# A change to a kernel

A Trainium2 kernel in Tile for eight cores. Each change is traced through the code before it is run; then its result is given, and at the end why.

## The kernel

This version passes the check below. Parts that the changes do not touch are left out, as marked.

~~~python
import numpy as np
import ml_dtypes
import concourse.bass as bass
import concourse.tile as tile
from concourse import mybir
from concourse.libnrt import PhysicalAddress, get_dma_mask_from_physical, logical_to_physical_core_id
F32 = mybir.dt.float32
BF16 = mybir.dt.bfloat16
FP16 = mybir.dt.float16
AF = mybir.ActivationFunctionType
OP = mybir.AluOpType
AX = mybir.AxisListType
NCORES = 8
T = 512
C = 256
FF = 1024
NE = 8
CAP = 96
SL = NE * CAP
ST = CAP + 1
BIG = 1.0e30
def input_shard_spec():
    return {}
def _tables():
    tab = np.zeros((NCORES, 24), np.float32)
    for c in range(NCORES):
        for r in range(NCORES):
            tab[c, r] = 512.0 * (c - 1 - r) if r < c else 0.0
            tab[c, 8 + r] = 0.0 if r < c else -BIG
        m = 1.0 if c > 0 else 0.0
        tab[c, 16] = m
        tab[c, 17] = (m - 1.0) * BIG
    cf = np.zeros((128, 513 + 32 + 32 + 8 + 32), np.float32)
    cf[:, 0:513] = np.arange(513, dtype=np.float32)[None]
    cf[:, 513:545] = np.tile(np.arange(8, dtype=np.float32) * ST, 4)[None]
    cf[:, 545:577] = np.tile(8.0 - np.arange(8, dtype=np.float32), 4)[None]
# ... lines 37 to 45 left out
    ch = np.zeros((128, SL + 256), np.float16)
# ... lines 47 to 50 left out
def kernel(tc, ins, outs):
    nc = tc.nc
    ET = mybir.EngineType
    FB_ENG = (ET.Activation, ET.PE, ET.DVE, ET.SP, ET.Pool)
    SKIP = "a count of 512 tokens"
    nc.scalar.preload_act_table_set("natural_log_exp_and_others")
    I = {k.replace("L0_", "").replace("attn_", ""): v[tuple(slice(None) for _ in v.shape)] for k, v in ins.items()}
# ... lines 58 to 60 left out
    V, S, G, PE = nc.vector, nc.scalar, nc.gpsimd, nc.tensor
    SYNC = mybir.DependencyInfo(mybir.DependencyClass.Sync, mybir.DependencyReason.DATA)
    NOSYNC = mybir.DependencyInfo(mybir.DependencyClass.NoSync, mybir.DependencyReason.DATA)
# ... lines 64 to 68 left out
    d_ch = nc.inline_tensor(chn, name="chn")
    pid = nc.sync.partition_id()
    from contextlib import ExitStack
    with ExitStack() as es:
        cst = es.enter_context(tc.sbuf_pool(name="cst", bufs=1))
        wts = es.enter_context(tc.sbuf_pool(name="wts", bufs=1))
        act = es.enter_context(tc.sbuf_pool(name="act", bufs=1))
        es1 = ExitStack()
        p1 = es1.enter_context(tc.sbuf_pool(name="p1", bufs=1))
        esA = ExitStack()
        raww = esA.enter_context(tc.sbuf_pool(name="raww", bufs=1))
        def t(shape, dt=F32, name=None, pool=cst, **k):
            return pool.tile(shape, dt, name=name, **k)
        xb = t([128, 4, C], BF16, "xb")
        nc.sync.dma_start(out=xb[:], in_=xin[bass.ds(pid * T, T), :].rearrange("(i p) c -> p i c", p=128))
        prA = t([5, C], BF16, "prA")
        prB = t([6, C], BF16, "prB")
        for n, k in enumerate(["att_mix_k", "att_mix_v", "ln1_g", "ln1_b", "att_mix_r"]):
            nc.gpsimd.dma_start(out=prA[n:n + 1, :], in_=I[k].flatten().unsqueeze(0))
        raw = {}
        cb = t([128, 386], BF16, "cb")
        nc.scalar.dma_start(out=cb[:], in_=d_cb[:])
        for n in ["Wk", "Wv", "Wr"]:
# ... lines 92 to 96 left out
        idb, trib, oneb, anti = cb[:, 0:128], cb[:, 128:256], cb[:, 256:384], cb[0:2, 384:386]
        tab = t([128, 24], F32, "tab")
        nc.sync.dma_start(out=tab[:], in_=d_tab[bass.ds(pid, 1), :].squeeze(0).partition_broadcast(128))
        for n, k in enumerate(["time_decay", "time_first", "ln2_g", "ln2_b", "ffn_mix_k", "ffn_mix_r"]):
            nc.gpsimd.dma_start(out=prB[n:n + 1, :], in_=I[k].flatten().unsqueeze(0))
# ... lines 102 to 105 left out
        for n in ["Wo", "Wr_ffn"]:
            raw[n] = t([128, 2, C], BF16, "raw" + n, raww)
            nc.sync.dma_start(out=raw[n][:], in_=I[n].rearrange("(h p) c -> p h c", p=128))
        raw["Wk_ffn"] = t([128, 8, C], BF16, "rawWkf", p1)
        nc.sync.dma_start(out=raw["Wk_ffn"][:], in_=I["Wk_ffn"].rearrange("(h p) c -> p h c", p=128))
        raw["Wv_ffn"] = t([128, 2, FF], BF16, "rawWvf", p1)
        nc.sync.dma_start(out=raw["Wv_ffn"][:], in_=I["Wv_ffn"].rearrange("(h p) c -> p h c", p=128))
        wg = t([128, 2, NE], BF16, "wg")
        nc.sync.dma_start(out=wg[:], in_=I["ffn_Wg"].rearrange("(h p) e -> p h e", p=128))
        ch = t([128, SL + 256], FP16, "ch")
        nc.sync.dma_start(out=ch[:], in_=d_ch[:])
# ... lines 117 to 122 left out
        def loadw(e, pool, after=None):
            a = t([128, 2, FF], BF16, f"w1_{e}", pool)
            b = t([128, 2, FF], BF16, f"w2_{e}", pool)
            c = t([128, 8, C], BF16, f"w3_{e}", pool)
            s1 = I["ffn_w1s"] if e == 0 else I["ffn_W1"][e - 1]
            s2 = I["ffn_w2s"] if e == 0 else I["ffn_W2"][e - 1]
            s3 = I["ffn_w3s"] if e == 0 else I["ffn_W3"][e - 1]
            for d in (nc.sync.dma_start(out=a[:], in_=s1.rearrange("(h p) f -> p h f", p=128)),
                      nc.sync.dma_start(out=b[:], in_=s2.rearrange("(h p) f -> p h f", p=128)),
                      nc.sync.dma_start(out=c[:], in_=s3.rearrange("(h p) c -> p h c", p=128))):
                if after is not None:
                    tc.add_manual_dep(d.ins, after.ins.name, SYNC, reason="the exchange goes first")
            w1.append(a); w2.append(b); w3.append(c)
        for e in range(2):
            loadw(e, wts)
        neghalf = t([128, 8], F32, "neghalf")
        V.memset(neghalf[:], -0.5)
        epsc = t([128, 4], F32, "epsc")
# ... lines 141 to 143 left out
        x0 = t([128, 4, C], F32, "x0", p1)
        x0h = t([1, C], F32, "x0h", p1)
        x1 = t([128, 4, C], F32, "x1", p1)
        x1h = t([1, C], F32, "x1h", p1)
        with es1:
# ... lines 149 to 151 left out
            warm = t([128, 512], BF16, "warm", wk)
            V.memset(warm[:], 0.0)
            wps = ps1.tile([128, 512], F32, name="wps", tag="pj", bufs=4)
            def keep_warm(n, after=None):
                for _ in range(n):
                    m = PE.matmul(wps[:], lhsT=warm[:, 0:128], rhs=warm[:], start=True, stop=True, skip_group_check=True)
                    if after is not None:
                        tc.add_manual_dep(m.ins, after.ins.name, SYNC, reason="keeps the PE clock up")
# ... lines 160 to 163 left out
            def P(n, h):
                return prm[:, h, n:n + 1]
            def params(src, n0, n):
                p = ps1.tile([128, 512], BF16, name="pp_ps", tag="tr", bufs=3)
                for h in range(2):
                    PE.transpose(p[:, h * 16:h * 16 + n], src[:, h * 128:(h + 1) * 128], idb[0:n, 0:n])
                V.tensor_copy(prm[:, :, n0:n0 + n], p[:, 0:32].rearrange("p (h n) -> p h n", h=2)[:, :, 0:n])
                V.tensor_scalar(omx[:, :, n0:n0 + n], prm[:, :, n0:n0 + n], -1.0, 1.0, OP.mult, OP.add)
            WA, WB = {}, {}
            def transw(n, eng=None):
                p = ps1.tile([128, 2, C], BF16, name="wtp", tag="tr", bufs=3)
                for cc in range(2):
                    for dd in range(2):
                        PE.transpose(p[:, cc, dd * 128:(dd + 1) * 128], raw[n][:, dd, cc * 128:(cc + 1) * 128], idb)
                w = t([128, 2, C], BF16, "T" + n, p1)
                if eng is V:
                    V.tensor_copy(w[:], p[:])
                else:
                    S.copy(w[:], p[:])
                return w
            def mixw(w, n, mixn):
                a = t([128, 2, C], BF16, "A" + n, p1)
                b = t([128, 2, C], BF16, "B" + n, p1)
                for cc in range(2):
                    V.tensor_scalar(a[:, cc, :], w[:, cc, :], prm[:, cc, mixn:mixn + 1], None, OP.mult)
                    V.tensor_scalar(b[:, cc, :], w[:, cc, :], omx[:, cc, mixn:mixn + 1], None, OP.mult)
                return a, b
            TW = {n: transw(n) for n in ("Wk", "Wv")}
# ... lines 192 to 208 left out
            params(prA, 0, 5)
# ... lines 210 to 216 left out
            tails = ps1.tile([128, 16], F32, name="tails", tag="tail")
            for h in range(2):
                p = ps1.tile([128, 512], BF16, name="xnTp", tag="tr", bufs=3)
# ... lines 220 to 232 left out
            params(prB, TD, 6)
# ... lines 234 to 238 left out
            V.tensor_scalar(u60[:], prm[:, :, TF], -1.0, 40.0, OP.mult, OP.add)
# ... lines 240 to 242 left out
            def proj(n, h, tcol):
                p = ps1.tile([128, 512], F32, name="pj", tag="pj", bufs=4)
                ds_ = slice(h * 128, (h + 1) * 128)
                k = 0
                for W, off in ((WA[n], 2), (WB[n], 1)):
                    for cc in range(2):
                        PE.matmul(p[:], lhsT=W[:, cc, ds_], rhs=xnT[:, cc, off:off + 512], start=k == 0, stop=k == 3)
                        k += 1
                k = 0
                for W, off in ((WA[n], 1), (WB[n], 0)):
                    for cc in range(2):
                        PE.matmul(tails[:, tcol:tcol + 1], lhsT=W[:, cc, ds_], rhs=xnT[:, cc, off:off + 1], start=k == 0, stop=k == 3, skip_group_check=True)
                        k += 1
                return p
# ... lines 257 to 267 left out
            V.memset(ppS[:, :, 0:1], -BIG)
            V.memset(abS[:, :, :, 0:1], 0.0)
            st6 = t([128, 6], F32, "st6", wk)
            d0s = []
            for h in range(2):
                w = wdec[:, h:h + 1]
                V.tensor_tensor_scan(ppS[:, h, 1:513], w.to_broadcast([128, 512]), kS[:, h, 0:512], -BIG, OP.add, OP.max)
                d0 = t([128, 513], F32, "d0", tmp)
                V.tensor_tensor(d0[:], kS[:, h, :], ppS[:, h, :], OP.subtract)
                m1 = t([128, 513], F32, "m1", tmp)
                m2 = t([128, 513], F32, "m2", tmp)
                ek = t([128, 513], BF16, "ek", tmp)
                S.activation(m1[:, 0:512], d0[:, 0:512], AF.Relu, scale=-1.0, bias=w)
                S.activation(ek[:, 0:512], m1[:, 0:512], AF.Exp, scale=-1.0)
                S.activation(m2[:, 0:512], d0[:, 0:512], AF.Relu, bias=ewp[:, h:h + 1])
                S.activation(m2[:, 0:512], m2[:, 0:512], AF.Exp, scale=-1.0)
                d0s.append((d0, m1, m2, ek, t([128, 513], BF16, "ekv", tmp)))
            for h in range(2):
                d0, m1, m2, ek, ekv = d0s[h]
                V.tensor_tensor(ekv[:, 0:512], ek[:, 0:512], vS[:, h, 0:512], OP.mult)
                V.tensor_tensor_scan(bbS[:, h, 1:513], m2[:, 0:512], ek[:, 0:512], 0.0, OP.mult, OP.add)
                V.tensor_tensor_scan(aaS[:, h, 1:513], m2[:, 0:512], ekv[:, 0:512], 0.0, OP.mult, OP.add)
# ... lines 290 to 292 left out
            stp = ps1.tile([6, 128], F32, name="stp", tag="tail")
# ... lines 294 to 299 left out
            WA["Wr"], WB["Wr"] = mixw(transw("Wr", V), "Wr", MR)
            wj = t([128, 2, 513], F32, "wj", wk)
            wco = t([128, 2, 8], F32, "wco", wk)
            for h in range(2):
                G.tensor_scalar(wj[:, h, :], iotaj, wdec[:, h:h + 1], None, OP.mult)
                V.scalar_tensor_tensor(wco[:, h, :], tab[:, 0:8], wdec[:, h:h + 1], tab[:, 8:16], OP.mult, OP.add)
            for i in range(4):
# ... lines 307 to 310 left out
                G.tensor_scalar(x0[:, i, :], xb[:, i, :], mv[:, i, 0:1], rs0[:, i:i + 1], OP.subtract, OP.mult)
# ... lines 312 to 316 left out
            yl, qs, sr = [], [], []
            for h in range(2):
                d0, m3, ld, ed, num = d0s[h]
                V.tensor_scalar(m3[:], d0[:], u60[:, h:h + 1], None, OP.min)
                S.activation(ed[:], m3[:], AF.Exp, bias=P(TF, h))
# ... lines 322 to 325 left out
                S.activation(ld[:], den[:], AF.Ln)
                rd = den
                S.activation(rd[:], ld[:], AF.Exp, scale=-1.0)
                q = d0
                G.tensor_tensor(q[:], wj[:, h, :], ld[:], OP.add)
# ... lines 331 to 334 left out
                y_ = t([128, 513], BF16, "yl", tmp)
                V.tensor_tensor(y_[:], num[:], rd[:], OP.mult)
                yl.append(y_); qs.append(q); sr.append(s_)
            WoT = transw("Wo", V)
            WA["Wr_ffn"], WB["Wr_ffn"] = mixw(transw("Wr_ffn", V), "Wr_ffn", FR)
            wgs = ps1.tile([128, NE], F32, name="wgs", tag="tail")
# ... lines 341 to 345 left out
            evT = ps1.tile([128, 8, 6], F32, name="evT", tag="tail")
# ... lines 347 to 349 left out
            Et = t([128, 2, 8], F32, "Et", wk)
            got = V.tensor_tensor(Et[:], ev4[:, 2], wco[:], OP.add)
# ... lines 352 to 355 left out
            for h in range(2):
                V.tensor_scalar(qs[h][:], qs[h][:], Pm[:, h:h + 1], 43.0, OP.subtract, OP.min)
            V.tensor_tensor(Et[:], Et[:], Pm[:].unsqueeze(2).to_broadcast([128, 2, 8]), OP.subtract)
            S.activation(Et[:], Et[:], AF.Exp)
            GAB = t([128, 2, 2, 8], F32, "GAB", wk)
            for s in range(2):
                V.tensor_tensor(GAB[:, s], ev4[:, s], Et[:], OP.mult)
            AB0 = t([128, 2, 2], F32, "AB0", wk)
            V.tensor_reduce(AB0[:], GAB[:], axis=AX.X, op=OP.add)
            rw = t([128, 2, 513], BF16, "rw", p1)
            tts = []
            for h in range(2):
                te = d0s[h][3]
                S.activation(te[:], qs[h][:], AF.Exp)
                tts.append(te)
            for h in range(2):
                S.activation(qs[h][:], tts[h][:], AF.Ln, bias=AB0[:, 1, h:h + 1])
            for h in range(2):
                V.tensor_tensor(yl[h][:], yl[h][:], tts[h][:], OP.mult)
                V.tensor_scalar(yl[h][:], yl[h][:], AB0[:, 0, h:h + 1], None, OP.add)
                V.tensor_tensor(yl[h][:], yl[h][:], sr[h][:], OP.mult)
                g_ = d0s[h][4]
                S.activation(g_[:], qs[h][:], AF.Exp, scale=-1.0)
                V.tensor_tensor(rw[:, h, :], yl[h][:], g_[:], OP.mult)
# ... lines 380 to 391 left out
            for i in (0, 1, -1, 2, 3):
                n = 1 if i < 0 else 128
                p = ps1.tile([n, C], F32, name="ao", tag="pj", bufs=4)
                js = slice(0, 1) if i < 0 else slice(1 + i * 128, 1 + (i + 1) * 128)
                for d in range(2):
                    PE.matmul(p[:], lhsT=rw[:, d, js], rhs=WoT[:, d, :], start=d == 0, stop=d == 1)
                xo = x1h[:] if i < 0 else x1[:, i, :]
                xi = x0h[:] if i < 0 else x0[:, i, :]
                V.tensor_tensor(xo, xi, p[:], OP.add)
# ... lines 401 to 405 left out
                if i >= 0:
                    V.scalar_tensor_tensor(nb2[:, k:k + 1], mv2[:, k, 0:1], -1.0, rs2[:, k:k + 1], OP.mult, OP.mult)
                    pl_after.append(S.activation(xn2[:, i, :], x1[:, i, :], AF.Identity, bias=nb2[:, k:k + 1], scale=rs2[:, k:k + 1]))
                else:
                    V.tensor_scalar(xn2h[:], x1h[:], mv2[0:1, 4, 0:1], rs2[0:1, 4:5], OP.subtract, OP.mult)
            WkfT = t([128, 2, FF], BF16, "WkfT", p1)
            WvfT = t([128, 8, C], BF16, "WvfT", p1)
            for cc_ in range(2):
                for g in range(2):
                    p = ps1.tile([128, 512], BF16, name="wtp2", tag="tr", bufs=3)
# ... lines 416 to 418 left out
            for g in range(4):
                p = ps1.tile([128, 2, C], BF16, name="wtp3", tag="tr", bufs=3)
# ... lines 421 to 424 left out
            pl = S.preload_act_table_set("gelu_and_others")
            for x_ in pl_after:
                tc.add_manual_dep(pl.ins, x_.ins.name, NOSYNC, reason="table order")
# ... lines 428 to 430 left out
            for h in range(2):
                p = ps1.tile([128, 514], BF16, name="x2p", tag="tr", bufs=3)
# ... lines 433 to 436 left out
                if h == 0:
                    S.activation(x2T[:, h, 1:513], p[:, 2:514], AF.Identity, bias=P(BN2, h), scale=P(GN2, h))
                    S.activation(x2T[:, h, 0:1], p[:, 0:1], AF.Identity, bias=P(BN2, h), scale=P(GN2, h))
                else:
                    V.tensor_scalar(x2T[:, h, 1:513], p[:, 2:514], P(GN2, h), P(BN2, h), OP.mult, OP.add)
                    V.tensor_scalar(x2T[:, h, 0:1], p[:, 0:1], P(GN2, h), P(BN2, h), OP.mult, OP.add)
# ... lines 443 to 448 left out
            for f in range(8):
                p = ps1.tile([128, 512], F32, name="kf", tag="pj", bufs=4)
# ... lines 451 to 455 left out
            ths = []
            for i in range(4):
                p = ps1.tile([128, C], F32, name="rr", tag="tr", bufs=3)
# ... lines 459 to 464 left out
                S.activation(th[:], p[:], AF.Tanh, scale=0.5)
                ths.append(th)
            x2 = t([128, 4, C], F32, "x2", wk)
# ... lines 468 to 471 left out
            X = t([128, 4, C], F32, "X", act)
            hi = t([128, 4, C], BF16, "hi", act)
            hiT = t([128, 2, 512], BF16, "hiT", act)
            XT = t([128, 2, 512], F32, "XT", wk)
            lg = ps1.tile([128, 4, NE], F32, name="lg", tag="tail")
            def norm(src, k):
                V.bn_stats(st3[:, k, :], src)
                V.bn_aggr(mv3[:, k, :], st3[:, k, :])
                G.tensor_scalar(rs3[:, k:k + 1], mv3[:, k, 1:2], 1e-5, None, OP.add)
                G.tensor_tensor(rs3[:, k:k + 1], rs3[:, k:k + 1], neghalf[:, 0:1], OP.pow)
                G.tensor_scalar(nb3[:, k:k + 1], mv3[:, k, 0:1], -1.0, None, OP.mult)
                G.tensor_tensor(nb3[:, k:k + 1], nb3[:, k:k + 1], rs3[:, k:k + 1], OP.mult)
            kvps = []
            for i in range(4):
                p2 = ps1.tile([128, C], F32, name="kvp", tag="pj", bufs=4)
                for f in range(8):
                    PE.matmul(p2[:], lhsT=kfT[:, f, i * 128:(i + 1) * 128], rhs=WvfT[:, f, :], start=f == 0, stop=f == 7)
                kvps.append(p2)
            for i in range(4):
                p2, th = kvps[i], ths[i]
                V.scalar_tensor_tensor(th[:], th[:], 1.0, p2[:], OP.add, OP.mult)
                V.scalar_tensor_tensor(x2[:, i, :], th[:], 0.5, x1[:, i, :], OP.mult, OP.add)
                norm(x2[:, i, :], i)
                S.activation(x2[:, i, :], x2[:, i, :], AF.Identity, bias=nb3[:, i:i + 1], scale=rs3[:, i:i + 1])
                V.tensor_tensor(X[:, i, :], x2[:, i, :], xb[:, i, :], OP.add)
                px = ps1.tile([128, 2, 128], F32, name="xtp", tag="tr", bufs=3)
# ... lines 498 to 503 left out
                S.activation(hi[:, i, :], X[:, i, :], AF.Identity, bias=nb3[:, 4 + i:5 + i], scale=rs3[:, 4 + i:5 + i])
                ph = ps1.tile([128, 2, 128], BF16, name="hlp", tag="tr", bufs=3)
                for h in range(2):
                    PE.transpose(ph[:, h, :], hi[:, i, h * 128:(h + 1) * 128], idb)
                V.tensor_copy(hiT[:, :, i * 128:(i + 1) * 128], ph[:])
# ... lines 509 to 516 left out
            cum = ps1.tile([128, 5, NE], F32, name="cum", tag="tail")
# ... lines 518 to 528 left out
        with ExitStack() as es2:
# ... lines 530 to 534 left out
            yps = [ps2.tile([128, 2, C], F32, name=f"y{i}") for i in range(2)]
            def yt(i):
                return yps[i // 2][:, i % 2, :]
            hs_ = t([128, 8, 512], BF16, "hsh", mo)
            for f in range(8):
                p1 = ps2.tile([128, 512], F32, name="h1", tag="h", bufs=4)
                p2 = ps2.tile([128, 512], F32, name="h2", tag="h", bufs=4)
# ... lines 542 to 547 left out
            def dense_overflow(ev):
# ... lines 549 to 552 left out
                for f in range(8):
                    p1 = ps2.tile([128, 512], F32, name="o1", tag="h", bufs=4)
                    p2 = ps2.tile([128, 512], F32, name="o2", tag="h", bufs=4)
# ... lines 556 to 571 left out
            srp = ps2.tile([128, 512], F32, name="srp", tag="ms")
# ... lines 573 to 575 left out
            PT = t([128, NE, 512], BF16, "PT", mo)
# ... lines 577 to 579 left out
            HSL = SL // 2
            for h in range(2):
                for z in range(2):
                    p = ps2.tile([128, HSL], F32, name="gp", tag="h", bufs=4)
# ... lines 584 to 593 left out
            for e in range(NE):
# ... lines 595 to 598 left out
                for g in range(2):
                    p1 = ps2.tile([128, 4, CAP], F32, name="e1", tag="h", bufs=4)
                    p2 = ps2.tile([128, 4, CAP], F32, name="e2", tag="h", bufs=4)
# ... lines 602 to 607 left out
                    S.activation(g1[:], p1[:], AF.Gelu)
                    V.tensor_tensor(he[:, g * 4:(g + 1) * 4, :], g1[:], p2[:], OP.mult)
                p = ps2.tile([128, C], F32, name="yep", tag="ms")
# ... lines 611 to 625 left out
            S.preload_act_table_set("natural_log_exp_and_others")
            fin = t([128, 4, C], BF16, "fin", mo)
            orr = out.rearrange("(r i p) c -> p r i c", r=8, p=128)
            for i in range(4):
# ... lines 630 to 634 left out
                V.scalar_tensor_tensor(nb[:], mv5[:, i, 0:1], -1.0, rs5[:, i:i + 1], OP.mult, OP.mult)
# ... lines 636 to 651 left out
~~~

## The check

Each version is built for the chip and then run in the instruction-level simulator with its race detector on. The run must end, and the outputs must be finite and agree with the reference within bounds. A version can fail by a data race, a semaphore race, a deadlock, NaN or inf, wrong values, a read of memory that it has not written, or a refusal by the build. The simulator fills memory that was never written with NaN and refuses most reads of bytes that still belong to an earlier tile. Tile gives a tile its slot at its first write; tiles of one tag take their slots in the order in which the code first writes them, while other ready work may be reordered; a deadlock over slots is found when the kernel is built. The race detector takes semaphore waits and drains, with what follows from them, as order. Queue order serves between TensorE's matmuls and transposes, except in the row-tile case below; on another engine it does not order a compute instruction's write after an earlier compute instruction's read, whatever the distance. It also counts as data races, when nothing orders them, two engines on one PSUM bank and 32-partition quadrant, reads included; two matmuls from different row tiles of one tiling mode into one bank and quadrant; and two Pool instructions in which different Q7 cores both read or both write the same 16 partitions, the cores being counted from each operand's start partition. A wait on an engine's compute instruction covers its earlier compute instructions. Most reads of SBUF or PSUM bytes last written under another tensor's name are refused, padding included.

## Change 1, to the kernel above

~~~diff
--- before.py
+++ after.py
@@ -26,7 +26,7 @@
     for c in range(NCORES):
         for r in range(NCORES):
             tab[c, r] = 512.0 * (c - 1 - r) if r < c else 0.0
-            tab[c, 8 + r] = 0.0 if r < c else -BIG
+            tab[c, 8 + r] = 0.0 if r < c else -2.0 * BIG
         m = 1.0 if c > 0 else 0.0
         tab[c, 16] = m
         tab[c, 17] = (m - 1.0) * BIG
@@ -81,14 +81,14 @@
             return pool.tile(shape, dt, name=name, **k)
         xb = t([128, 4, C], BF16, "xb")
         nc.sync.dma_start(out=xb[:], in_=xin[bass.ds(pid * T, T), :].rearrange("(i p) c -> p i c", p=128))
-        prA = t([5, C], BF16, "prA")
-        prB = t([6, C], BF16, "prB")
-        for n, k in enumerate(["att_mix_k", "att_mix_v", "ln1_g", "ln1_b", "att_mix_r"]):
-            nc.gpsimd.dma_start(out=prA[n:n + 1, :], in_=I[k].flatten().unsqueeze(0))
+        prA = t([7, C], BF16, "prA")
+        prB = t([4, C], BF16, "prB")
+        for n, k in enumerate(["att_mix_k", "att_mix_v", "ln1_g", "ln1_b", "att_mix_r", "time_decay", "time_first"]):
+            (nc.gpsimd if n < 5 else nc.scalar).dma_start(out=prA[n:n + 1, :], in_=I[k].flatten().unsqueeze(0))
         raw = {}
         cb = t([128, 386], BF16, "cb")
         nc.scalar.dma_start(out=cb[:], in_=d_cb[:])
-        for n in ["Wk", "Wv", "Wr"]:
+        for n in ["Wk", "Wv"]:
             raw[n] = t([128, 2, C], BF16, "raw" + n, raww)
             nc.scalar.dma_start(out=raw[n][:], in_=I[n].rearrange("(h p) c -> p h c", p=128))
         xh = t([2, C], BF16, "xh")
@@ -97,23 +97,12 @@
         idb, trib, oneb, anti = cb[:, 0:128], cb[:, 128:256], cb[:, 256:384], cb[0:2, 384:386]
         tab = t([128, 24], F32, "tab")
         nc.sync.dma_start(out=tab[:], in_=d_tab[bass.ds(pid, 1), :].squeeze(0).partition_broadcast(128))
-        for n, k in enumerate(["time_decay", "time_first", "ln2_g", "ln2_b", "ffn_mix_k", "ffn_mix_r"]):
-            nc.gpsimd.dma_start(out=prB[n:n + 1, :], in_=I[k].flatten().unsqueeze(0))
         idf = t([128, 128], F32, "idf")
         nc.sync.dma_start(out=idf[:], in_=d_idf[:])
         cf = t([128, 617], F32, "cf")
         nc.sync.dma_start(out=cf[:], in_=d_cf[:])
-        for n in ["Wo", "Wr_ffn"]:
-            raw[n] = t([128, 2, C], BF16, "raw" + n, raww)
-            nc.sync.dma_start(out=raw[n][:], in_=I[n].rearrange("(h p) c -> p h c", p=128))
-        raw["Wk_ffn"] = t([128, 8, C], BF16, "rawWkf", p1)
-        nc.sync.dma_start(out=raw["Wk_ffn"][:], in_=I["Wk_ffn"].rearrange("(h p) c -> p h c", p=128))
-        raw["Wv_ffn"] = t([128, 2, FF], BF16, "rawWvf", p1)
-        nc.sync.dma_start(out=raw["Wv_ffn"][:], in_=I["Wv_ffn"].rearrange("(h p) c -> p h c", p=128))
+        ch = t([128, SL + 256], FP16, "ch")
         wg = t([128, 2, NE], BF16, "wg")
-        nc.sync.dma_start(out=wg[:], in_=I["ffn_Wg"].rearrange("(h p) e -> p h e", p=128))
-        ch = t([128, SL + 256], FP16, "ch")
-        nc.sync.dma_start(out=ch[:], in_=d_ch[:])
         iotaj = cf[:, 0:513]
         ectab, wt8, slotid, ovid = cf[:, 513:545], cf[:, 545:577], cf[:, 577:585], cf[:, 585:593]
         iotaS, idh, oneh = ch[:, 0:SL], ch[:, SL:SL + 128], ch[:, SL + 128:SL + 256]
@@ -133,10 +122,6 @@
                 if after is not None:
                     tc.add_manual_dep(d.ins, after.ins.name, SYNC, reason="the exchange goes first")
             w1.append(a); w2.append(b); w3.append(c)
-        for e in range(2):
-            loadw(e, wts)
-        neghalf = t([128, 8], F32, "neghalf")
-        V.memset(neghalf[:], -0.5)
         epsc = t([128, 4], F32, "epsc")
         V.memset(epsc[:, 0:1], 1e-5)
         V.memset(epsc[:, 1:2], 1e-10)
@@ -144,14 +129,15 @@
         x0 = t([128, 4, C], F32, "x0", p1)
         x0h = t([1, C], F32, "x0h", p1)
         x1 = t([128, 4, C], F32, "x1", p1)
-        x1h = t([1, C], F32, "x1h", p1)
+        x0hh = t([1, C], BF16, "x0hh", p1)
+        x0hl = t([1, C], BF16, "x0hl", p1)
         with es1:
             ps1 = es1.enter_context(tc.psum_pool(name="ps1", bufs=1))
             wk = esA.enter_context(tc.sbuf_pool(name="wk", bufs=1))
             tmp = esA.enter_context(tc.sbuf_pool(name="tmp", bufs=2))
-            warm = t([128, 512], BF16, "warm", wk)
+            warm = t([128, 512], BF16, "warm")
             V.memset(warm[:], 0.0)
-            wps = ps1.tile([128, 512], F32, name="wps", tag="pj", bufs=4)
+            wps = ps1.tile([128, 512], F32, name="wps")
             def keep_warm(n, after=None):
                 for _ in range(n):
                     m = PE.matmul(wps[:], lhsT=warm[:, 0:128], rhs=warm[:], start=True, stop=True, skip_group_check=True)
@@ -167,8 +153,9 @@
                 p = ps1.tile([128, 512], BF16, name="pp_ps", tag="tr", bufs=3)
                 for h in range(2):
                     PE.transpose(p[:, h * 16:h * 16 + n], src[:, h * 128:(h + 1) * 128], idb[0:n, 0:n])
-                V.tensor_copy(prm[:, :, n0:n0 + n], p[:, 0:32].rearrange("p (h n) -> p h n", h=2)[:, :, 0:n])
+                ev = V.tensor_copy(prm[:, :, n0:n0 + n], p[:, 0:32].rearrange("p (h n) -> p h n", h=2)[:, :, 0:n])
                 V.tensor_scalar(omx[:, :, n0:n0 + n], prm[:, :, n0:n0 + n], -1.0, 1.0, OP.mult, OP.add)
+                return ev
             WA, WB = {}, {}
             def transw(n, eng=None):
                 p = ps1.tile([128, 2, C], BF16, name="wtp", tag="tr", bufs=3)
@@ -206,7 +193,22 @@
             V.scalar_tensor_tensor(nb1[:], mv[:, 0:4, 0], -1.0, rs1[:, 0:4], OP.mult, OP.mult)
             S.activation(lnv[:, 4:5], mv[:, 4, 1:2], AF.Ln, bias=epsc[:, 1:2], scale=1.0 + 1e-5)
             S.activation(rs1[:, 4:5], lnv[:, 4:5], AF.Exp, scale=-0.5)
-            params(prA, 0, 5)
+            first = params(prA, 0, 7)
+            def later(d, after=first):
+                tc.add_manual_dep(d.ins, after.ins.name, SYNC, reason="small loads go first")
+            for n in ["Wr", "Wo", "Wr_ffn"]:
+                raw[n] = t([128, 2, C], BF16, "raw" + n, raww)
+                later(nc.sync.dma_start(out=raw[n][:], in_=I[n].rearrange("(h p) c -> p h c", p=128)))
+            for n, k in enumerate(["ln2_g", "ln2_b", "ffn_mix_k", "ffn_mix_r"]):
+                later(nc.sync.dma_start(out=prB[n:n + 1, :], in_=I[k].flatten().unsqueeze(0)))
+            later(nc.sync.dma_start(out=wg[:], in_=I["ffn_Wg"].rearrange("(h p) e -> p h e", p=128)))
+            raw["Wk_ffn"] = t([128, 8, C], BF16, "rawWkf", p1)
+            later(nc.sync.dma_start(out=raw["Wk_ffn"][:], in_=I["Wk_ffn"].rearrange("(h p) c -> p h c", p=128)))
+            raw["Wv_ffn"] = t([128, 2, FF], BF16, "rawWvf", p1)
+            later(nc.sync.dma_start(out=raw["Wv_ffn"][:], in_=I["Wv_ffn"].rearrange("(h p) c -> p h c", p=128)))
+            later(nc.sync.dma_start(out=ch[:], in_=d_ch[:]))
+            for e in range(2):
+                loadw(e, wts, first)
             xn = t([128, 4, C], BF16, "xn", wk)
             xnh = t([2, C], BF16, "xnh", wk)
             for i in (0, 1, 2):
@@ -230,18 +232,17 @@
             V.tensor_scalar(xnT[:, :, 0:2], xnT[:, :, 0:2], tab[:, 16:17], None, OP.mult)
             for n, m in [("Wk", MK), ("Wv", MV)]:
                 WA[n], WB[n] = mixw(TW[n], n, m)
-            params(prB, TD, 6)
             ewp = t([128, 2], F32, "ewp")
             wdec = t([128, 2], F32, "wdec")
             u60 = t([128, 2], F32, "u60")
             S.activation(ewp[:], prm[:, :, TD], AF.Exp)
             V.tensor_scalar(wdec[:], ewp[:], -1.0, None, OP.mult)
-            V.tensor_scalar(u60[:], prm[:, :, TF], -1.0, 40.0, OP.mult, OP.add)
+            V.tensor_scalar(u60[:], prm[:, :, TF], -1.0, 20.0, OP.mult, OP.add)
             kS = t([128, 2, 513], F32, "kS", wk)
             vS = t([128, 2, 513], BF16, "vS", wk)
             rS = t([128, 2, 513], F32, "rS", wk)
             def proj(n, h, tcol):
-                p = ps1.tile([128, 512], F32, name="pj", tag="pj", bufs=4)
+                p = ps1.tile([128, 512], F32, name="pj", tag="pj", bufs=3)
                 ds_ = slice(h * 128, (h + 1) * 128)
                 k = 0
                 for W, off in ((WA[n], 2), (WB[n], 1)):
@@ -265,28 +266,26 @@
             ppS = t([128, 2, 513], F32, "ppS", wk)
             abS = t([128, 2, 2, 513], BF16, "abS", wk)
             aaS, bbS = abS[:, 0], abS[:, 1]
-            V.memset(ppS[:, :, 0:1], -BIG)
             V.memset(abS[:, :, :, 0:1], 0.0)
             st6 = t([128, 6], F32, "st6", wk)
+            V.tensor_copy(ppS[:, :, 0:1], kS[:, :, 0:1])
             d0s = []
             for h in range(2):
                 w = wdec[:, h:h + 1]
-                V.tensor_tensor_scan(ppS[:, h, 1:513], w.to_broadcast([128, 512]), kS[:, h, 0:512], -BIG, OP.add, OP.max)
-                d0 = t([128, 513], F32, "d0", tmp)
-                V.tensor_tensor(d0[:], kS[:, h, :], ppS[:, h, :], OP.subtract)
-                m1 = t([128, 513], F32, "m1", tmp)
-                m2 = t([128, 513], F32, "m2", tmp)
+                V.tensor_tensor_scan(ppS[:, h, 1:513], w.to_broadcast([128, 512]), kS[:, h, 0:512], kS[:, h, 0:1], OP.add, OP.max)
+                za = t([128, 513], F32, "za", tmp)
+                zb = t([128, 513], F32, "zb", tmp)
                 ek = t([128, 513], BF16, "ek", tmp)
-                S.activation(m1[:, 0:512], d0[:, 0:512], AF.Relu, scale=-1.0, bias=w)
-                S.activation(ek[:, 0:512], m1[:, 0:512], AF.Exp, scale=-1.0)
-                S.activation(m2[:, 0:512], d0[:, 0:512], AF.Relu, bias=ewp[:, h:h + 1])
-                S.activation(m2[:, 0:512], m2[:, 0:512], AF.Exp, scale=-1.0)
-                d0s.append((d0, m1, m2, ek, t([128, 513], BF16, "ekv", tmp)))
-            for h in range(2):
-                d0, m1, m2, ek, ekv = d0s[h]
+                G.tensor_tensor(zb[:, 0:512], ppS[:, h, 0:512], ppS[:, h, 1:513], OP.subtract)
+                V.tensor_tensor(za[:, 0:512], kS[:, h, 0:512], ppS[:, h, 1:513], OP.subtract)
+                S.activation(ek[:, 0:512], za[:, 0:512], AF.Exp)
+                S.activation(zb[:, 0:512], zb[:, 0:512], AF.Exp, bias=w)
+                d0s.append((t([128, 513], F32, "d0", tmp), za, zb, ek, t([128, 513], BF16, "ekv", tmp)))
+            for h in range(2):
+                d0, za, r1, ek, ekv = d0s[h]
                 V.tensor_tensor(ekv[:, 0:512], ek[:, 0:512], vS[:, h, 0:512], OP.mult)
-                V.tensor_tensor_scan(bbS[:, h, 1:513], m2[:, 0:512], ek[:, 0:512], 0.0, OP.mult, OP.add)
-                V.tensor_tensor_scan(aaS[:, h, 1:513], m2[:, 0:512], ekv[:, 0:512], 0.0, OP.mult, OP.add)
+                V.tensor_tensor_scan(bbS[:, h, 1:513], r1[:, 0:512], ek[:, 0:512], 0.0, OP.mult, OP.add)
+                V.tensor_tensor_scan(aaS[:, h, 1:513], r1[:, 0:512], ekv[:, 0:512], 0.0, OP.mult, OP.add)
                 if h == 0:
                     V.tensor_copy(st6[:, 4:6], ppS[:, :, 512])
             V.tensor_copy(st6[:, 0:4].rearrange("p (s h) -> p s h", s=2), abS[:, :, :, 512])
@@ -297,9 +296,12 @@
                 (recv,) = cc.sems
                 inc = cc.remote_dma_broadcast_einops(every[:], mine[:], remote_sem=recv, repeat="R p f -> S p R f")
                 cc.wait_inc(recv, inc, acquire=[every[:]])
+            params(prB, GN2, 4)
             WA["Wr"], WB["Wr"] = mixw(transw("Wr", V), "Wr", MR)
             wj = t([128, 2, 513], F32, "wj", wk)
             wco = t([128, 2, 8], F32, "wco", wk)
+            Et = t([128, 2, 9], F32, "Et", wk)
+            V.memset(Et[:, :, 8:9], -BIG)
             for h in range(2):
                 G.tensor_scalar(wj[:, h, :], iotaj, wdec[:, h:h + 1], None, OP.mult)
                 V.scalar_tensor_tensor(wco[:, h, :], tab[:, 0:8], wdec[:, h:h + 1], tab[:, 8:16], OP.mult, OP.add)
@@ -308,33 +310,29 @@
                     S.activation(lnv[:, 5:10], mv[:, :, 1], AF.Ln, bias=epsc[:, 0:1])
                     S.activation(rs0[:], lnv[:, 5:10], AF.Exp, scale=-0.5)
                     V.tensor_scalar(x0h[:], xh[0:1, :], mv[0:1, 4, 0:1], rs0[0:1, 4:5], OP.subtract, OP.mult)
+                    G.tensor_copy(x0hh[:], x0h[:])
+                    G.tensor_tensor(x0hl[:], x0h[:], x0hh[:], OP.subtract)
                 G.tensor_scalar(x0[:, i, :], xb[:, i, :], mv[:, i, 0:1], rs0[:, i:i + 1], OP.subtract, OP.mult)
             for h in range(2):
                 G.tensor_tensor(wj[:, h, :], ppS[:, h, :], wj[:, h, :], OP.subtract)
                 p = proj("Wr", h, 4 + h)
                 V.tensor_scalar(rS[:, h, 1:513], p[:], -43.0, None, OP.max)
                 V.tensor_scalar(rS[:, h, 0:1], tails[:, 4 + h:5 + h], -43.0, None, OP.max)
-            yl, qs, sr = [], [], []
-            for h in range(2):
-                d0, m3, ld, ed, num = d0s[h]
-                V.tensor_scalar(m3[:], d0[:], u60[:, h:h + 1], None, OP.min)
-                S.activation(ed[:], m3[:], AF.Exp, bias=P(TF, h))
+            nums, dens, sr = [], [], []
+            for h in range(2):
+                d0, ld, r1, ed, num = d0s[h]
+                G.tensor_tensor(d0[:], kS[:, h, :], ppS[:, h, :], OP.subtract)
+                V.tensor_scalar(d0[:], d0[:], u60[:, h:h + 1], None, OP.min)
+                S.activation(ed[:], d0[:], AF.Exp, bias=P(TF, h))
                 den = t([128, 513], BF16, "den", tmp)
                 V.tensor_tensor(num[:], ed[:], vS[:, h, :], OP.mult)
                 V.tensor_tensor(num[:], num[:], aaS[:, h, :], OP.add)
                 V.tensor_tensor(den[:], ed[:], bbS[:, h, :], OP.add)
-                S.activation(ld[:], den[:], AF.Ln)
-                rd = den
-                S.activation(rd[:], ld[:], AF.Exp, scale=-1.0)
-                q = d0
-                G.tensor_tensor(q[:], wj[:, h, :], ld[:], OP.add)
                 s_ = t([128, 513], BF16, "sr", tmp)
                 S.activation(rS[:, h, :], rS[:, h, :], AF.Exp, scale=-1.0)
                 S.activation(rS[:, h, :], rS[:, h, :], AF.Ln, bias=1.0)
                 S.activation(s_[:], rS[:, h, :], AF.Exp, scale=-1.0)
-                y_ = t([128, 513], BF16, "yl", tmp)
-                V.tensor_tensor(y_[:], num[:], rd[:], OP.mult)
-                yl.append(y_); qs.append(q); sr.append(s_)
+                nums.append(num); dens.append(den); sr.append(s_)
             WoT = transw("Wo", V)
             WA["Wr_ffn"], WB["Wr_ffn"] = mixw(transw("Wr_ffn", V), "Wr_ffn", FR)
             wgs = ps1.tile([128, NE], F32, name="wgs", tag="tail")
@@ -347,36 +345,33 @@
             for r in range(8):
                 PE.transpose(evT[:, r, :], every[:, r, :], idf[0:6, 0:6])
             ev4 = evT[:].rearrange("p r (s h) -> p s h r", h=2)
-            Et = t([128, 2, 8], F32, "Et", wk)
-            got = V.tensor_tensor(Et[:], ev4[:, 2], wco[:], OP.add)
+            got = V.tensor_tensor(Et[:, :, 0:8], ev4[:, 2], wco[:], OP.add)
             for e in range(2, 7):
                 loadw(e, wts, got)
             Pm = t([128, 2], F32, "Pm", wk)
             V.tensor_reduce(Pm[:], Et[:], axis=AX.X, op=OP.max)
-            for h in range(2):
-                V.tensor_scalar(qs[h][:], qs[h][:], Pm[:, h:h + 1], 43.0, OP.subtract, OP.min)
-            V.tensor_tensor(Et[:], Et[:], Pm[:].unsqueeze(2).to_broadcast([128, 2, 8]), OP.subtract)
-            S.activation(Et[:], Et[:], AF.Exp)
+            V.tensor_tensor(Et[:, :, 0:8], Et[:, :, 0:8], Pm[:].unsqueeze(2).to_broadcast([128, 2, 8]), OP.subtract)
+            S.activation(Et[:, :, 0:8], Et[:, :, 0:8], AF.Exp)
+            rw = t([128, 2, 513], BF16, "rw", p1)
+            for h in range(2):
+                V.tensor_scalar(wj[:, h, :], wj[:, h, :], Pm[:, h:h + 1], 22.0, OP.subtract, OP.min)
+                S.activation(d0s[h][3][:], wj[:, h, :], AF.Exp)
             GAB = t([128, 2, 2, 8], F32, "GAB", wk)
             for s in range(2):
-                V.tensor_tensor(GAB[:, s], ev4[:, s], Et[:], OP.mult)
+                V.tensor_tensor(GAB[:, s], ev4[:, s], Et[:, :, 0:8], OP.mult)
             AB0 = t([128, 2, 2], F32, "AB0", wk)
             V.tensor_reduce(AB0[:], GAB[:], axis=AX.X, op=OP.add)
-            rw = t([128, 2, 513], BF16, "rw", p1)
-            tts = []
-            for h in range(2):
-                te = d0s[h][3]
-                S.activation(te[:], qs[h][:], AF.Exp)
-                tts.append(te)
-            for h in range(2):
-                S.activation(qs[h][:], tts[h][:], AF.Ln, bias=AB0[:, 1, h:h + 1])
-            for h in range(2):
-                V.tensor_tensor(yl[h][:], yl[h][:], tts[h][:], OP.mult)
-                V.tensor_scalar(yl[h][:], yl[h][:], AB0[:, 0, h:h + 1], None, OP.add)
-                V.tensor_tensor(yl[h][:], yl[h][:], sr[h][:], OP.mult)
-                g_ = d0s[h][4]
-                S.activation(g_[:], qs[h][:], AF.Exp, scale=-1.0)
-                V.tensor_tensor(rw[:, h, :], yl[h][:], g_[:], OP.mult)
+            for h in range(2):
+                E_ = d0s[h][3]
+                V.tensor_tensor(dens[h][:], dens[h][:], E_[:], OP.mult)
+                S.activation(wj[:, h, :], dens[h][:], AF.Ln, bias=AB0[:, 1, h:h + 1])
+                V.tensor_tensor(nums[h][:], nums[h][:], E_[:], OP.mult)
+                V.tensor_scalar(nums[h][:], nums[h][:], AB0[:, 0, h:h + 1], None, OP.add)
+                V.tensor_tensor(nums[h][:], nums[h][:], sr[h][:], OP.mult)
+            for h in range(2):
+                S.activation(dens[h][:], wj[:, h, :], AF.Exp, scale=-1.0)
+                last = V.tensor_tensor(rw[:, h, :], nums[h][:], dens[h][:], OP.mult)
+            keep_warm(4, last)
             esA.close()
             wk = es1.enter_context(tc.sbuf_pool(name="wk2", bufs=1))
             tmp = es1.enter_context(tc.sbuf_pool(name="tmp2", bufs=2))
@@ -391,23 +386,28 @@
             pl_after = []
             for i in (0, 1, -1, 2, 3):
                 n = 1 if i < 0 else 128
-                p = ps1.tile([n, C], F32, name="ao", tag="pj", bufs=4)
+                p = ps1.tile([n, C], F32, name="ao", tag="pj", bufs=3)
                 js = slice(0, 1) if i < 0 else slice(1 + i * 128, 1 + (i + 1) * 128)
                 for d in range(2):
-                    PE.matmul(p[:], lhsT=rw[:, d, js], rhs=WoT[:, d, :], start=d == 0, stop=d == 1)
-                xo = x1h[:] if i < 0 else x1[:, i, :]
-                xi = x0h[:] if i < 0 else x0[:, i, :]
-                V.tensor_tensor(xo, xi, p[:], OP.add)
+                    PE.matmul(p[:], lhsT=rw[:, d, js], rhs=WoT[:, d, :], start=d == 0, stop=d == 1 and i >= 0)
+                if i < 0:
+                    for part in (x0hh, x0hl):
+                        PE.matmul(p[:], lhsT=oneb[0:1, 0:1], rhs=part[:], start=False, stop=part is x0hl)
+                    xo = p[:]
+                else:
+                    xo = x1[:, i, :]
+                    add = V.tensor_tensor(xo, x0[:, i, :], p[:], OP.add)
+                    keep_warm(3, add)
                 k = 4 if i < 0 else i
                 V.bn_stats(st2[0:n, k, :], xo)
                 V.bn_aggr(mv2[0:n, k, :], st2[0:n, k, :])
                 S.activation(ln2v[0:n, k:k + 1], mv2[0:n, k, 1:2], AF.Ln, bias=epsc[0:n, 0:1])
                 pl_after.append(S.activation(rs2[0:n, k:k + 1], ln2v[0:n, k:k + 1], AF.Exp, scale=-0.5))
+                V.scalar_tensor_tensor(nb2[0:n, k:k + 1], mv2[0:n, k, 0:1], -1.0, rs2[0:n, k:k + 1], OP.mult, OP.mult)
                 if i >= 0:
-                    V.scalar_tensor_tensor(nb2[:, k:k + 1], mv2[:, k, 0:1], -1.0, rs2[:, k:k + 1], OP.mult, OP.mult)
                     pl_after.append(S.activation(xn2[:, i, :], x1[:, i, :], AF.Identity, bias=nb2[:, k:k + 1], scale=rs2[:, k:k + 1]))
                 else:
-                    V.tensor_scalar(xn2h[:], x1h[:], mv2[0:1, 4, 0:1], rs2[0:1, 4:5], OP.subtract, OP.mult)
+                    pl_after.append(S.activation(xn2h[:], p[:], AF.Identity, bias=nb2[0:1, 4:5], scale=rs2[0:1, 4:5]))
             WkfT = t([128, 2, FF], BF16, "WkfT", p1)
             WvfT = t([128, 8, C], BF16, "WvfT", p1)
             for cc_ in range(2):
@@ -422,9 +422,12 @@
                     for dd in range(2):
                         PE.transpose(p[:, f, dd * 128:(dd + 1) * 128], raw["Wv_ffn"][:, dd, (g * 2 + f) * 128:(g * 2 + f + 1) * 128], idb)
                 S.copy(WvfT[:, g * 2:(g + 1) * 2, :], p[:])
-            pl = S.preload_act_table_set("gelu_and_others")
-            for x_ in pl_after:
-                tc.add_manual_dep(pl.ins, x_.ins.name, NOSYNC, reason="table order")
+            def table(name, after):
+                pl = S.preload_act_table_set(name)
+                for x_ in after:
+                    tc.add_manual_dep(pl.ins, x_.ins.name, NOSYNC, reason="table order")
+                return pl
+            table("gelu_and_others", pl_after)
             x2T = t([128, 2, 513], BF16, "x2T", wk)
             xB = t([128, 2, 512], BF16, "xB", wk)
             xk2 = t([128, 2, 512], BF16, "xk2", wk)
@@ -434,12 +437,8 @@
                 PE.transpose(p[:, 0:1], xn2h[:, hs], idb[0:1, 0:1])
                 for i in range(4):
                     PE.transpose(p[:, 2 + i * 128:2 + (i + 1) * 128], xn2[:, i, hs], idb)
-                if h == 0:
-                    S.activation(x2T[:, h, 1:513], p[:, 2:514], AF.Identity, bias=P(BN2, h), scale=P(GN2, h))
-                    S.activation(x2T[:, h, 0:1], p[:, 0:1], AF.Identity, bias=P(BN2, h), scale=P(GN2, h))
-                else:
-                    V.tensor_scalar(x2T[:, h, 1:513], p[:, 2:514], P(GN2, h), P(BN2, h), OP.mult, OP.add)
-                    V.tensor_scalar(x2T[:, h, 0:1], p[:, 0:1], P(GN2, h), P(BN2, h), OP.mult, OP.add)
+                V.tensor_scalar(x2T[:, h, 1:513], p[:, 2:514], P(GN2, h), P(BN2, h), OP.mult, OP.add)
+                V.tensor_scalar(x2T[:, h, 0:1], p[:, 0:1], P(GN2, h), P(BN2, h), OP.mult, OP.add)
                 V.tensor_scalar(x2T[:, h, 0:1], x2T[:, h, 0:1], tab[:, 16:17], None, OP.mult)
             for h in range(2):
                 V.tensor_scalar(xB[:, h, :], x2T[:, h, 0:512], omx[:, h, FK:FK + 1], None, OP.mult)
@@ -447,13 +446,13 @@
                 V.tensor_tensor(xk2[:, h, :], xk2[:, h, :], xB[:, h, :], OP.add)
             kfT = t([128, 8, 512], BF16, "kfT", wk)
             for f in range(8):
-                p = ps1.tile([128, 512], F32, name="kf", tag="pj", bufs=4)
+                p = ps1.tile([128, 512], F32, name="kf", tag="pj", bufs=3)
                 for cc_ in range(2):
                     PE.matmul(p[:], lhsT=WkfT[:, cc_, f * 128:(f + 1) * 128], rhs=xk2[:, cc_, :], start=cc_ == 0, stop=cc_ == 1)
                 rl = t([128, 512], BF16, "rl", tmp)
                 S.activation(rl[:], p[:], AF.Relu)
                 V.tensor_tensor(kfT[:, f, :], rl[:], rl[:], OP.mult)
-            ths = []
+            ths, tanhs = [], []
             for i in range(4):
                 p = ps1.tile([128, C], F32, name="rr", tag="tr", bufs=3)
                 k = 0
@@ -462,38 +461,41 @@
                         PE.matmul(p[:], lhsT=x2T[:, cc_, off + i * 128:off + (i + 1) * 128], rhs=W[:, cc_, :], start=k == 0, stop=k == 3)
                         k += 1
                 th = t([128, C], F32, "th", tmp, bufs=4)
-                S.activation(th[:], p[:], AF.Tanh, scale=0.5)
+                tanhs.append(S.activation(th[:], p[:], AF.Tanh, scale=0.5))
                 ths.append(th)
+            table("natural_log_exp_and_others", tanhs)
             x2 = t([128, 4, C], F32, "x2", wk)
             st3 = t([128, 8, 6], F32, "st3", wk)
             mv3 = t([128, 8, 2], F32, "mv3", wk)
             rs3 = t([128, 8], F32, "rs3", wk)
             nb3 = t([128, 8], F32, "nb3", wk)
+            ln3 = t([128, 8], F32, "ln3", wk)
             X = t([128, 4, C], F32, "X", act)
             hi = t([128, 4, C], BF16, "hi", act)
             hiT = t([128, 2, 512], BF16, "hiT", act)
             XT = t([128, 2, 512], F32, "XT", wk)
             lg = ps1.tile([128, 4, NE], F32, name="lg", tag="tail")
+            lastx = []
             def norm(src, k):
                 V.bn_stats(st3[:, k, :], src)
                 V.bn_aggr(mv3[:, k, :], st3[:, k, :])
-                G.tensor_scalar(rs3[:, k:k + 1], mv3[:, k, 1:2], 1e-5, None, OP.add)
-                G.tensor_tensor(rs3[:, k:k + 1], rs3[:, k:k + 1], neghalf[:, 0:1], OP.pow)
-                G.tensor_scalar(nb3[:, k:k + 1], mv3[:, k, 0:1], -1.0, None, OP.mult)
-                G.tensor_tensor(nb3[:, k:k + 1], nb3[:, k:k + 1], rs3[:, k:k + 1], OP.mult)
+                S.activation(ln3[:, k:k + 1], mv3[:, k, 1:2], AF.Ln, bias=epsc[:, 0:1])
+                lastx.append(S.activation(rs3[:, k:k + 1], ln3[:, k:k + 1], AF.Exp, scale=-0.5))
             kvps = []
             for i in range(4):
-                p2 = ps1.tile([128, C], F32, name="kvp", tag="pj", bufs=4)
+                if i % 2 == 0:
+                    kv2 = ps1.tile([128, 2, C], F32, name="kvp", tag="pj", bufs=3)
+                p2 = kv2[:, i % 2, :]
                 for f in range(8):
-                    PE.matmul(p2[:], lhsT=kfT[:, f, i * 128:(i + 1) * 128], rhs=WvfT[:, f, :], start=f == 0, stop=f == 7)
+                    PE.matmul(p2, lhsT=kfT[:, f, i * 128:(i + 1) * 128], rhs=WvfT[:, f, :], start=f == 0, stop=f == 7)
                 kvps.append(p2)
+            wdep = []
             for i in range(4):
                 p2, th = kvps[i], ths[i]
-                V.scalar_tensor_tensor(th[:], th[:], 1.0, p2[:], OP.add, OP.mult)
-                V.scalar_tensor_tensor(x2[:, i, :], th[:], 0.5, x1[:, i, :], OP.mult, OP.add)
+                V.scalar_tensor_tensor(th[:], th[:], 1.0, p2, OP.add, OP.mult)
+                wdep.append(V.scalar_tensor_tensor(x2[:, i, :], th[:], 0.5, x1[:, i, :], OP.mult, OP.add))
                 norm(x2[:, i, :], i)
-                S.activation(x2[:, i, :], x2[:, i, :], AF.Identity, bias=nb3[:, i:i + 1], scale=rs3[:, i:i + 1])
-                V.tensor_tensor(X[:, i, :], x2[:, i, :], xb[:, i, :], OP.add)
+                wdep.append(V.scalar_tensor_tensor(X[:, i, :], x2[:, i, :], rs3[:, i:i + 1], xb[:, i, :], OP.mult, OP.add))
                 px = ps1.tile([128, 2, 128], F32, name="xtp", tag="tr", bufs=3)
                 for h in range(2):
                     PE.transpose(px[:, h, :], X[:, i, h * 128:(h + 1) * 128], idf[:])
@@ -501,11 +503,17 @@
                 for h in range(2):
                     PE.matmul(lg[:, i, :], lhsT=XT[:, h, i * 128:(i + 1) * 128], rhs=wgc[:, h, :], start=h == 0, stop=h == 1, skip_group_check=True)
                 norm(X[:, i, :], 4 + i)
-                S.activation(hi[:, i, :], X[:, i, :], AF.Identity, bias=nb3[:, 4 + i:5 + i], scale=rs3[:, 4 + i:5 + i])
+                V.scalar_tensor_tensor(nb3[:, i:i + 1], mv3[:, 4 + i, 0:1], -1.0, rs3[:, 4 + i:5 + i], OP.mult, OP.mult)
+                S.activation(hi[:, i, :], X[:, i, :], AF.Identity, bias=nb3[:, i:i + 1], scale=rs3[:, 4 + i:5 + i])
                 ph = ps1.tile([128, 2, 128], BF16, name="hlp", tag="tr", bufs=3)
                 for h in range(2):
                     PE.transpose(ph[:, h, :], hi[:, i, h * 128:(h + 1) * 128], idb)
-                V.tensor_copy(hiT[:, :, i * 128:(i + 1) * 128], ph[:])
+                S.copy(hiT[:, :, i * 128:(i + 1) * 128], ph[:])
+            for d in wdep[1:]:
+                keep_warm(2, d)
+            table("gelu_and_others", lastx)
+            noff = t([128, 4], F32, "noff", act)
+            G.tensor_tensor(noff[:], mv3[:, 0:4, 0], rs3[:, 0:4], OP.mult)
             mx = t([128, 4], F32, "mx", wk)
             V.tensor_reduce(mx[:], lg[:], axis=AX.X, op=OP.max)
             eq = t([128, 4, NE], F32, "eq", wk)
@@ -605,7 +613,7 @@
                                 ff = (g * 4 + f) * 128
                                 PE.matmul(p[:, f, :], lhsT=w[:, h, ff:ff + 128], rhs=xg[:, h, es_], start=h == 0, stop=h == 1)
                     g1 = t([128, 4, CAP], BF16, "g1e", mt)
-                    S.activation(g1[:], p1[:], AF.Gelu)
+                    gl = S.activation(g1[:], p1[:], AF.Gelu)
                     V.tensor_tensor(he[:, g * 4:(g + 1) * 4, :], g1[:], p2[:], OP.mult)
                 p = ps2.tile([128, C], F32, name="yep", tag="ms")
                 for f in range(8):
@@ -623,7 +631,7 @@
             mv5 = t([128, 4, 2], F32, "mv5", mo)
             rs5 = t([128, 4], F32, "rs5", mo)
             ln5 = t([128, 4], F32, "ln5", mo)
-            S.preload_act_table_set("natural_log_exp_and_others")
+            table("natural_log_exp_and_others", [gl])
             fin = t([128, 4, C], BF16, "fin", mo)
             orr = out.rearrange("(r i p) c -> p r i c", r=8, p=128)
             for i in range(4):
@@ -632,7 +640,8 @@
                 S.activation(ln5[:, i:i + 1], mv5[:, i, 1:2], AF.Ln, bias=epsc[:, 0:1])
                 S.activation(rs5[:, i:i + 1], ln5[:, i:i + 1], AF.Exp, scale=-0.5)
                 nb = t([128, 1], F32, "nb", mt)
-                V.scalar_tensor_tensor(nb[:], mv5[:, i, 0:1], -1.0, rs5[:, i:i + 1], OP.mult, OP.mult)
+                V.scalar_tensor_tensor(nb[:], mv5[:, i, 0:1], rs5[:, i:i + 1], noff[:, i:i + 1], OP.mult, OP.add)
+                V.tensor_scalar(nb[:], nb[:], -1.0, None, OP.mult)
                 tt = t([128, C], F32, "tt", mt)
                 S.activation(tt[:], yt(i), AF.Identity, bias=nb[:], scale=rs5[:, i:i + 1])
                 V.tensor_tensor(fin[:, i, :], tt[:], X[:, i, :], OP.add)
~~~

### Trace

1. The diff in order.
- `_tables`: the mask in `tab[c, 8+r]` becomes `-2.0 * BIG`.
- `prA` takes seven rows and `prB` four; rows 5 and 6 of `prA` come by `nc.scalar`.
- `Wr`, `Wo`, `Wr_ffn`, `Wk_ffn`, `Wv_ffn`, `wg`, `ch`, the `prB` rows and the weights that `loadw` takes for e = 0 and 1 load after `first`.
- `neghalf` and `x1h` go; `x0hh` and `x0hl` arrive. `warm` moves to `cst`, and `wps` gets its own tag.
- `params` returns its copy and is called with (prA, 0, 7) and (prB, GN2, 4).
- The scan starts from `kS[:, h, 0:1]`, with new exponents in `za` and `zb`. Clamps become 20 and 22. `Et` gets nine columns.
- The `ao` loop adds the halo row through the PE; `nb2` is written for k = 4.
- `pj` falls to three slots, and `kvp` is packed two to a bank.
- `norm` uses Ln and Exp; X keeps its mean, and `noff` takes it off at the end. Table preloads get a helper.

2. PSUM space. Before, `pj` 4, `tr` 3 and `tail` 1 made 8 banks. Now `pj` 3, `wps` 1, `tr` 3 and `tail` 1 also make 8. `kv2` is 2 × 256 × 4 = 2048 bytes, exactly one bank.

3. SBUF. `warm` takes 1024 bytes from `wk` to `cst`. `x1h` (1024) is replaced by two tiles of 512. `yl` (two of about 1026) disappears, and `ln3` and `noff` are tiny. Growth in the later phases is about 1 KiB; the total cannot be formed from the print.

4. Parameter columns. `params(prA, 0, 5)` and `params(prB, TD, 6)` gave 0..4 and then `time_decay`, `time_first`, `ln2_g` in order, so TD = 5, TF = 6, GN2 = 7. The new calls fill 0..6 and 7..10. In the transpose, the 7 columns from `h * 16` stay within each half's 16. `P(TF, h)` and `prm[:, :, TD]` are read after the first call, and `P(GN2, h)` and `omx[.., FK]` after the second. Every column has a writer before its reader.

5. Do the moved DMAs cast? The Trainium skill allows a cast only on SWDGE. `time_decay` and the ln2 rows now go by scalar and sync into BF16. The passing code loads `xin`, `Wk` and `ffn_Wg` into BF16 by sync or scalar, so those are BF16 in DRAM; the vectors' dtype is not printed. This stays a small risk of refusal.

6. Can `later` close a cycle? `first` needs `prA` and `cb`, neither of which waits on it. `stp` shares tag `tail` with `tails`, whose last access is the `Wr` projection. So `stp` needs the Wr projection, which needs `raw["Wr"]`, which needs `first`. `transw("Wr")` and `params(prB)` take `tr` slots that V or S copies free, and none of these needs the exchange. The chain is acyclic.

7. The scan on core 0. Core 0's halo `kS[..,0]` should be -1e30 through `tab[c, 17]`; the line that applies it is left out. `ppS[0]` = -1e30 and `ppS[1]` = max(-1e30 + w, -1e30) = -1e30. `za[0]` = 0, so `ek` = 1; `zb[0]` = 0. At j = 1, `ppS[2]` = k1, `zb` = about -1e30 and Exp gives 0, so the dummy mass dies. At j = 511 the difference is ordinary. On other cores `ppS[0]` = k0 with aa = bb = 0, so any reference exponent is right, and `ppS[1]` = k0 because w < 0.

8. The combine on core 0. All eight `Et` values are about -2e30 and the ninth is -1e30, so `Pm` = -1e30. Subtracting gives -1e30, and Exp gives 0; hence AB0 = 0. For columns 0 and 1, `wj - Pm` = 0 and E = 1. Column 1 has `d0` near 1e30, clamped to 20 - u, so `ed` = e^20 against a dummy mass of 1: negligible. Columns 2 to 512 clamp to 22. The product is at most about e^42 = 1.7e18, finite in BF16 and F32. Ln sees a positive value. On core 3 the masked columns fall to 0, and the largest real one gives 1, so the denominator is positive there too. `Et[:, :, 8:9]` is memset before the reduce, and the other eight columns are written by `got`.

9. Tile reuse. `za`, `zb` and `ek` are read only on 0:512 where only 0:512 is written. `ed` writes all 513 of `ek` before `num` and `den`, and E overwrites it after them. `num` writes all of `ekv`. No unwritten column is read.

10. Halo row. The group starts at d = 0; stop is withheld for i < 0 and set on `x0hl`. `lhsT=oneb[0:1, 0:1]` is a one by its name, its fill being left out. K = 1 begins at row 0 like the K = 128 matmuls, so no second row-tile position arises. `x0hh` and `x0hl` come from Pool out of SBUF, from partition 0. bn_stats and then ScalarE read `p`; both are tracked reads, and `nb2` orders the second after the first.

11. Is `nb2` wide enough for column 4? Its allocation is in the left-out lines 380 to 391; the old code used columns 0 to 3 only. The printed lines do not settle it, so it remains a risk.

12. `kv2` banks. For i = 0, eight matmuls run from start to stop; then i = 1 starts in the same bank. The Trainium skill says `first_mm` clears bits, not data, so the finished half survives. The expert code packs groups likewise in `p[:, f, :]`. V's reads follow all four groups in the code, and same-bank pairs are serialized. `pj` rotates over three slots; each `ao` and `kf` tile has a reader that frees it, and `kvp` needs two.

13. `keep_warm`. `warm` lives in `cst` past `esA.close()`, and `wps` is never rotated. Its matmuls wait on V results traced earlier, so no cycle closes. PE writes to one bank are in queue order from one row tile.

14. Mean removal. X is now X plus mean·rs3 in each row. `hi` is normalized again, which removes a constant. The logits use `wgc`; with the column sums `wgs` it appears centred, which cancels a constant, though its lines are left out. At the end `nb` = -(mean5·rs5 + noff), so `fin` equals the old value. `noff` sits in `act`, written before `wk2` closes. `nb3[:, i]` is written before `hi` reads it.

15. Tables. Preloads hang on `tanhs`, `lastx` and `gl` by NOSYNC on the same engine. The Trainium skill says the back end places a load before each activation needing one, so a shifted preload costs time only. `neghalf` and `x1h` have no printed reader left.

16. Weighing. No printed line gives a certain fault. The remaining risks are the width of `nb2`, the vectors' dtype, and `wgc`. The riskiest new access is the second group in `kv2`, closed by `stop=f == 7` before the next start. The forecast is a pass.

Verdict before the run: it passes the check (chance of passing: 72 in 100).

### Result

The version passed the check.

## Why change 1 passed

A near version deadlocked:

~~~text
concourse.bass_interp.DeadlockException: Deadlock detected!
Core 0, ins I-562, BassTilePoolBoundary (release boundary of pool wk) from kernel.py::375 deadlocked waiting for instruction I-948, InstMatmult from kernel.py::143 to complete in instruction I-562
Core 0, ins I-562, BassTilePoolBoundary (release boundary of pool wk) from kernel.py::375 deadlocked waiting for instruction I-936, InstMatmult from kernel.py::143 to complete in instruction I-562
Core 0, ins I-562, BassTilePoolBoundary (release boundary of pool wk) from kernels/tile_own_fa7b2
~~~

From that version to this one:

~~~diff
--- before.py
+++ after.py
@@ -136,7 +136,7 @@
             wk = esA.enter_context(tc.sbuf_pool(name="wk", bufs=1))
             tmp = esA.enter_context(tc.sbuf_pool(name="tmp", bufs=2))
-            warm = t([128, 512], BF16, "warm", wk)
+            warm = t([128, 512], BF16, "warm")
             V.memset(warm[:], 0.0)
-            wps = ps1.tile([128, 512], F32, name="wps", tag="pj", bufs=4)
+            wps = ps1.tile([128, 512], F32, name="wps")
             def keep_warm(n, after=None):
                 for _ in range(n):
@@ -243,5 +243,5 @@
             rS = t([128, 2, 513], F32, "rS", wk)
             def proj(n, h, tcol):
-                p = ps1.tile([128, 512], F32, name="pj", tag="pj", bufs=4)
+                p = ps1.tile([128, 512], F32, name="pj", tag="pj", bufs=3)
                 ds_ = slice(h * 128, (h + 1) * 128)
                 k = 0
@@ -387,5 +387,5 @@
             for i in (0, 1, -1, 2, 3):
                 n = 1 if i < 0 else 128
-                p = ps1.tile([n, C], F32, name="ao", tag="pj", bufs=4)
+                p = ps1.tile([n, C], F32, name="ao", tag="pj", bufs=3)
                 js = slice(0, 1) if i < 0 else slice(1 + i * 128, 1 + (i + 1) * 128)
                 for d in range(2):
@@ -447,5 +447,5 @@
             kfT = t([128, 8, 512], BF16, "kfT", wk)
             for f in range(8):
-                p = ps1.tile([128, 512], F32, name="kf", tag="pj", bufs=4)
+                p = ps1.tile([128, 512], F32, name="kf", tag="pj", bufs=3)
                 for cc_ in range(2):
                     PE.matmul(p[:], lhsT=WkfT[:, cc_, f * 128:(f + 1) * 128], rhs=xk2[:, cc_, :], start=cc_ == 0, stop=cc_ == 1)
@@ -484,12 +484,14 @@
             kvps = []
             for i in range(4):
-                p2 = ps1.tile([128, C], F32, name="kvp", tag="pj", bufs=4)
+                if i % 2 == 0:
+                    kv2 = ps1.tile([128, 2, C], F32, name="kvp", tag="pj", bufs=3)
+                p2 = kv2[:, i % 2, :]
                 for f in range(8):
-                    PE.matmul(p2[:], lhsT=kfT[:, f, i * 128:(i + 1) * 128], rhs=WvfT[:, f, :], start=f == 0, stop=f == 7)
+                    PE.matmul(p2, lhsT=kfT[:, f, i * 128:(i + 1) * 128], rhs=WvfT[:, f, :], start=f == 0, stop=f == 7)
                 kvps.append(p2)
             wdep = []
             for i in range(4):
                 p2, th = kvps[i], ths[i]
-                V.scalar_tensor_tensor(th[:], th[:], 1.0, p2[:], OP.add, OP.mult)
+                V.scalar_tensor_tensor(th[:], th[:], 1.0, p2, OP.add, OP.mult)
                 wdep.append(V.scalar_tensor_tensor(x2[:, i, :], th[:], 0.5, x1[:, i, :], OP.mult, OP.add))
                 norm(x2[:, i, :], i)
~~~

The easiest place to break was `keep_warm`. Its matmuls now run as late as `for d in wdep[1:]`, after `esA.close()`, each tied by `tc.add_manual_dep` to a VectorE result. They read `warm` and write `wps`.

In the near version `warm` was a `wk` tile. The message shows the release boundary of `wk` waiting for I-948 and I-936, InstMatmult from one kernel line, which must be the warm-up matmul. The likely rest of the loop: those matmuls wait for `wdep` results; these write or depend on tiles such as `x2` in pool `wk2`, opened after `esA.close()`; and `wk2` reuses the space that `wk` has yet to give up. `t([128, 512], BF16, "warm")` puts the tile in `cst`, which outlives every use, so the boundary has no such matmul to await.

The rule, a tile's release follows all its accessors, is a language rule that the message shows at work.

Whether a second loop existed is open, since it is not in the printed message and was not run alone: with tag `pj`, late `wps` writes hold one of four slots, and the printed lines do not show that the other three could not serve the rest. `wps` now has its own tag; `bufs=3` frees that bank, and 3 + 1 + 3 + 1 makes 8. The packed `kv2` lets two tiles carry four `kvp` results.

The trace in hindsight. Step 13 decided it: "`warm` lives in `cst` past `esA.close()`, and `wps` is never rotated". That is the real protection, though step 16 ranked `kv2` as the riskiest access instead. The next reason in step 13, that the matmuls wait on VectorE results traced earlier, held in the near version too, so it does not rule out a cycle by itself. Step 6 is loose in one point: the last access of `tails` is VectorE's read into `rS` after the `Wr` projection, which leaves its chain acyclic all the same. No conclusion of a step proves false here. Recounted: 2 × 256 × 4 = 2048 bytes; e^42 is about 1.7e18; TD, TF, GN2 = 5, 6, 7. Step 5 guessed at DRAM dtypes, step 7 leaned on the unseen halo mask, step 10 on the name `oneb`, step 11 on the unseen `nb2`, step 14 on `wgc`. The pass settles for this build and simulator that the loads are accepted, that column 4 of `nb2` is in range, and that the values agree within bounds. A chip run is not run.

To carry over. When a helper's matmuls gain later calls tied to later results, check that each tile they touch lives in a pool, and under a tag, that nothing they wait for needs released first.
